# A change to a kernel

A Trainium2 kernel in raw Bass. Each change is traced through the code before it is run; then its result is given, and at the end why.

## The inputs

From the reference program:

~~~python
kernel_name = 'mk_gnn_ffn_d1_gnn_r32_7790d2'
~~~

The reference program's inputs, by name, type and shape:

~~~text
x: float32 [3125, 256]
src: int32 [50000]
dst: int32 [50000]
edge_attr_4: float32 [50000, 4]
edge_attr_8: float32 [50000, 8]
node_vec1: float32 [3125, 1]
L0_gnn_W_sc0: float32 [64, 64]
L0_gnn_W_sc1: float32 [64, 64]
L0_gnn_W_lin1_0: float32 [64, 64]
L0_gnn_W_lin1_1: float32 [64, 64]
L0_gnn_fc_w0: float32 [8, 64]
L0_gnn_fc_w1: float32 [64, 256]
L0_gnn_W_lin2_0: float32 [128, 64]
L0_gnn_W_lin2_1: float32 [128, 64]
L0_ffn_Wr: float32 [256, 8]
L0_ffn_W1s: float32 [256, 1024]
L0_ffn_b1s: float32 [1024]
L0_ffn_W2s: float32 [1024, 256]
L0_ffn_b2s: float32 [256]
L0_ffn_W1p: float32 [8, 256, 1024]
L0_ffn_b1p: float32 [8, 1024]
L0_ffn_W2p: float32 [8, 1024, 256]
L0_ffn_b2p: float32 [8, 256]
~~~

## The kernel

This version passes the check below. Parts that the changes do not touch are left out, as marked.

~~~python
from contextlib import ExitStack
import numpy as np
import concourse.bass as bass
from concourse import mybir
ALU = mybir.AluOpType
ACT = mybir.ActivationFunctionType
F32 = mybir.dt.float32
F32R = mybir.dt.float32r
I32 = mybir.dt.int32
AX_X = mybir.AxisListType.X
P = 128
NODES, FEAT, EDGES = 3125, 256, 50000
MUL, NB, RN, NUM_NEIGH = 64, 8, 64, 16.0
HID, EXPERTS = 1024, 8
EPS = 1e-5
NT = -(-NODES // P)
NPAD = NT * P
GROUP = 5
# ... lines 19 to 26 left out
TOK = 256
SUB = TOK // P
LEAST = 3
TILES = 2 * NPAD // TOK + 2 + LEAST * (EXPERTS - 2)
PIECES = 8
PLACES = (TILES + 2) * SUB
SLOTS = P * PLACES
KC = FEAT // P
FC = HID // P
SH = GROUP * P
SHH = SH // 2
WW = KC * HID + FC * FEAT
# ... lines 39 to 46 left out
def gnn_moe_kernel(nc, x, src_t, dst_t, dst_w, sh_t, ele_t, z_t, w_sc0, w_sc1, w_l0, w_l1, fc0, fc1, w_20, w_21,
# ... lines 48 to 56 left out
    with ExitStack() as whole:
# ... lines 58 to 63 left out
        counts_i = keep("counts_i", [1, 2 * EXPERTS + 1], I32)
        pos_i = keep("pos_i", [P, NT, 2], I32)
        meta_i = keep("meta_i", [P, NT, 2, 2], I32)
        logits = keep("logits", [P, NT, EXPERTS])
# ... lines 68 to 70 left out
        b1_sb = keep("x_b1", [P, EXPERTS + 1, FC])
# ... lines 72 to 96 left out
def chain_of(eng, sem):
    done = [0]
    def link(ins):
        done[0] += 1
        ins.then_inc(sem, 1)
        eng.wait_ge(sem, done[0])
    return link
def node_block(nc, v):
# ... lines 105 to 112 left out
    with ExitStack() as ctx:
# ... lines 114 to 275 left out
        def _(act):
# ... lines 277 to 303 left out
            def group(h, q, more):
# ... lines 305 to 313 left out
                first = act.snap(g * GROUP) if more else g * GROUP
                act.wait_ge(h_ready, (g + 1) * GROUP)
                act.dma_start(h_tab.rearrange("(t p) f -> p t f", p=P)[:, at(first, GROUP), :],
                              x_sb[:, at(first, GROUP), :]).then_inc(h_out, 16)
# ... lines 318 to 361 left out
def edge_block(nc, v):
# ... lines 363 to 373 left out
    with ExitStack() as ctx:
# ... lines 375 to 488 left out
        def _(dve):
# ... lines 490 to 521 left out
            with dve.Fori(0, R) as r:
# ... lines 523 to 546 left out
                def turn_of(r, k, q, last=False):
                    j = k * TURN + 2 + q
                    add_y(r, j - 2, q % 2)
                    if not last:
# ... lines 551 to 606 left out
def update_block(nc, v):
# ... lines 608 to 612 left out
    with ExitStack() as ctx:
# ... lines 614 to 620 left out
        wr = sb("u_wr", [P, KC, EXPERTS])
# ... lines 622 to 632 left out
        scoresT = sb("u_scoresT", [EXPERTS, 2, P])
# ... lines 634 to 653 left out
        def _(sp):
# ... lines 655 to 674 left out
            def store_rows(g, first):
                sp.wait_ge(xn_done, (g + 1) * GROUP)
                for src, dst in ((x_sb[:, at(first, GROUP), :], xnew_d), (xn[:], xn_d)):
                    sp.dma_start(dst[0:NPAD, :].rearrange("(t p) f -> p t f", p=P)[:, at(first, GROUP), :], src
# ... lines 679 to 688 left out
            with sp.Fori(0, NG // 2) as h:
                for q in range(2):
                    first = sp.snap((h * 2 + q + 1) * GROUP)
                    first_col = sp.snap((h * 2 + q) * SH)
                    store_cols(h * 2 + q, q, first_col)
                    store_rows(h * 2 + q + 1, first)
# ... lines 695 to 773 left out
        def _(act):
# ... lines 775 to 795 left out
            def copy_scores(g, q, j):
# ... lines 797 to 799 left out
                nc.scalar.activation(scoresT[:, i, :], psX[i][0:EXPERTS, FEAT:FEAT + P], ACT.Copy
                                     ).then_inc(scores_ready, 1)
            def copy_logits(g, q):
                act.wait_ge(scores_turned, (g + 1) * GROUP + 2)
                nc.scalar.activation(logits[:, at(g * GROUP, GROUP), :].rearrange("p j e -> p (j e)"),
                                     psL[q][:, 0:GROUP * EXPERTS], ACT.Copy).then_inc(logits_done, 1)
# ... lines 806 to 834 left out
        def _(pe):
# ... lines 836 to 838 left out
            def turn(g, q, j):
                t, i = g * GROUP + j, (q + j) % 2
                pe.wait_ge(yT_ready, t + 1)
                for b in range(2):
                    for half in range(2):
                        first = FEAT * b + P * half
                        ins = nc.tensor.transpose(psY[i][:, first:first + P],
                                                  y_sb[:, 2 * t + b, P * half:P * half + P], ident[:])
                ins.then_inc(turned, 1)
            def mix(g, q, j):
# ... lines 849 to 852 left out
                for half in range(2):
                    cols = o[:, 1:3, :] if half == 0 else o[:, 0::3, :]
                    for side in range(2):
                        for b in range(2):
                            first = FEAT * b + P * half + MUL * side
                            ins = nc.tensor.matmul(cols[MUL * b:MUL * (b + 1)], yT[:, i, first:first + MUL],
# ... lines 859 to 867 left out
            def score(g, q, j):
                t, i = g * GROUP + j, (q + j) % 2
                pe.wait_ge(xT_ready, t + 1 + 2)
                for k in range(KC):
                    ins = nc.tensor.matmul(psX[i][0:EXPERTS, FEAT:FEAT + P], wr[:, k, :], xT[:, i, k, :],
                                           start=(k == 0), stop=(k == KC - 1))
                ins.then_inc(scored, 1)
            def turn_scores(g, q, j):
# ... lines 876 to 880 left out
                nc.tensor.transpose(psL[q][:, EXPERTS * j:EXPERTS * (j + 1)], scoresT[:, i, :],
                                    ident[0:EXPERTS, 0:EXPERTS]).then_inc(scores_turned, 1)
# ... lines 883 to 911 left out
def route_steps(nc, v, sb, dve, link, psR, psT):
    logits, pos_i, meta_i, counts_i = v["logits"], v["pos_i"], v["meta_i"], v["counts_i"]
    E = EXPERTS
# ... lines 915 to 1023 left out
def load_w2(eng, raw, w2, e, sem):
    eng.dma_start(raw[:, KC * HID:].rearrange("p (k f) -> p k f", k=FC),
                  w2[at(e)].rearrange("o (k p) f -> p (o k) f", p=P)).then_inc(sem, 16)
def expert_blocks(nc, v):
    with ExitStack() as ctx:
# ... lines 1029 to 1032 left out
        b2_sb = sb("x_b2", [P, EXPERTS + 1, FEAT])
        slot_rows = sb("x_slot_rows", [P, SUB, FEAT])
        slot_index = sb("x_slot_index", [P, SUB], I32)
        meta_all = sb("x_meta_all", [P, TILES + 2, SUB, 2], I32)
# ... lines 1037 to 1051 left out
def down_product(nc, ps, hhi, hlo, whi, wlo, f):
    for n, (h, w) in enumerate(((hhi, whi), (hhi, wlo), (hlo, whi))):
        ins = nc.tensor.matmul(ps, h, w2_part(w, f), start=(f == 0 and n == 0), stop=(f == FC - 1 and n == 2))
    return ins
def shared_block(nc, v):
# ... lines 1057 to 1059 left out
    with ExitStack() as ctx:
        def sb(name, shape, dt=F32):
            return ctx.enter_context(nc.sbuf_tensor(name, shape, dt))
        def pb(name):
            return ctx.enter_context(nc.psum_tensor(name, [P, 512], F32))
        def sem(name):
            return ctx.enter_context(nc.semaphore(name))
        xhi, xlo = v["cols_hi"], v["cols_lo"]
        xnew = sb("s_xnew", [P, GROUP, FEAT])
        hf = [sb(f"s_hf{i}", [P, SHH]) for i in range(4)]
        hhi = sb("s_hhi", [P, FC, SH], F32R)
        hlo = sb("s_hlo", [P, FC, SH], F32R)
        biased = sb("s_biased", [P, 2, FEAT])
        ob = sb("s_ob", [P, GROUP, FEAT])
        TALL = [P, NT, EXPERTS]
        falling = sb("r_falling", [P, EXPERTS])
        token_i = sb("r_token", [P, NT], I32)
        shifted = sb("r_shifted", TALL)
        warm = sb("s_warm", [P, 2])
        expd = sb("r_expd", TALL)
        chosen = sb("r_chosen", TALL)
        psA = [pb(f"s_psA{i}") for i in range(4)]
        psB = [pb(f"s_psB{i}") for i in range(2)]
        psR, psT = pb("r_psR"), pb("r_psT")
        w_in, whi_done, wlo_done = v["w_in"], v["whi_done"], v["wlo_done"]
        b_in, xT_in, xnew_in = sem("s_b_in"), sem("s_xT_in"), sem("s_xnew_in")
        o_out = v["o_out"]
        sent = [sem(f"s_sent{i}") for i in range(2)]
        meta_in, ob_free, send_go = sem("s_meta_in"), sem("s_ob_free"), sem("s_send_go")
        up_done, gelu_done, hhi_done, hlo_done = sem("s_up_done"), sem("s_gelu_done"), sem("s_hhi_done"), sem("s_hlo_done")
        down_done, biased_done, ob_done = sem("s_down_done"), sem("s_biased_done"), sem("s_ob_done")
        whi_part, wlo_part = sem("s_whi_part"), sem("s_wlo_part")
        r_consts, r_step, shift_done, exp_done = sem("r_consts"), sem("r_step"), sem("r_shift_done"), sem("r_exp_done")
        chosen_done, counted, placed = sem("r_chosen_done"), sem("r_counted"), sem("r_placed")
        router = dict(v, falling=falling, token_i=token_i, shifted=shifted, expd=expd, chosen=chosen,
                      shift_done=shift_done, exp_done=exp_done, chosen_done=chosen_done, counted=counted, placed=placed)
        block = ctx.enter_context(nc.Block())
        WP = WW // (NG - 1)
        UP = 2 * FC
        @block.sync
        def _(sp):
            def load_xnew(tile):
                sp.dma_start(xnew[:], xnew_d.rearrange("(t p) f -> p t f", p=P)[:, at(tile, GROUP), :]
                             ).then_inc(xnew_in, 16)
            def store(tile):
                sp.dma_start(out[0:NPAD, :].rearrange("(t p) f -> p t f", p=P)[:, at(tile, GROUP), :], ob[:]
                             ).then_inc(o_out, 16)
            def load_columns(h, col):
                sp.wait_ge(up_done, (h + 1) * UP)
                for i, part in enumerate((xhi, xlo)):
                    sp.dma_start(part[:].bitcast(F32), xT_d[i, :, :, at(col, SH)]).then_inc(xT_in, 16)
            sp.dma_start(b2_sb[:], v["b2"].rearrange("(o e) f -> o e f", o=1).to_broadcast([P, EXPERTS + 1, FEAT])
                         ).then_inc(b_in, 16)
            load_xnew((NG - 1) * GROUP)
            load_w1(sp, raw, w1, 1, w_in)
            load_w2(sp, raw, w2, 1, w_in)
            sp.sem_inc(ob_free, 1)
            load_columns(0, 0)
            sp.wait_ge(ob_done, GROUP + 1)
            store((NG - 1) * GROUP)
            load_xnew(0)
            sp.wait_ge(o_out, 16)
            sp.sem_inc(ob_free, 1)
            with sp.Fori(1, NG - 1) as h:
                col = sp.snap(h * SH)
                tile = sp.snap(h * GROUP)
                before = sp.snap((h - 1) * GROUP)
                load_columns(h, col)
                sp.wait_ge(ob_done, (h + 1) * GROUP + 1)
                store(before)
                load_xnew(tile)
                sp.wait_ge(o_out, (h + 1) * 16)
                sp.sem_inc(ob_free, 1)
            sp.wait_ge(wlo_done, 2)
            load_w1(sp, raw, w1, 2, v["w1_in"])
            load_w2(sp, raw, w2, 2, v["w2_in"])
            sp.wait_ge(ob_done, NT + 1)
            store((NG - 2) * GROUP)
        @block.gpsimd
        def _(pool):
            pool.iota(falling[:], [[-1, EXPERTS]], base=EXPERTS, channel_multiplier=0,
# ... lines 1141 to 1151 stand in the diff
                if t % GROUP == 0 and g > 1:
                    pool.wait_ge(sent[g % 2], 32 * GROUP * (g // 2))
                for k in range(2):
                    turn_of(2 * t + k)
                    pool.sem_inc(send_go, 1)
                    pool.indirect_dma_start(
                        out=slots_d, out_offset=bass.IndirectOffsetOnAxis(ap=pos_i[:, t, k:k + 1], axis=0),
                        in_=meta_i[:, t, k, :], in_offset=None).then_inc(sent[g % 2], 16)
            pool.wait_ge(sent[0], 32 * GROUP * ((NG + 1) // 2))
            pool.wait_ge(sent[1], 32 * GROUP * (NG // 2))
            pool.dma_start(meta_all[:].rearrange("p n m c -> p (n m) c"), slots_d.rearrange("(p n) c -> p n c", p=P)
                           ).then_inc(meta_in, 16)
            pool.wait_ge(meta_in, 16)
            gather_rows(nc, pool, v, 0)
        @block.scalar
        def _(act):
            act.sem_inc(gelu_done, 4)
            nc.scalar.activation(warm[:, 0:1], v["ones"][:, 0:1], ACT.Exp)
            act.wait_ge(shift_done, 1)
            nc.scalar.activation(expd[:], shifted[:], ACT.Exp).then_inc(exp_done, 1)
            nc.scalar.activation(warm[:, 1:2], v["ones"][:, 0:1], ACT.Gelu)
            def hidden(g):
                def high(i):
                    f, half = i // 2, i % 2
                    act.wait_ge(gelu_done, g * UP + i + 1 + 4)
                    if i == 0:
                        act.wait_ge(down_done, g * GROUP + GROUP)
                    nc.scalar.activation(hhi[:, f, SHH * half:SHH * half + SHH], hf[i % 4][:], ACT.Copy
                                         ).then_inc(hhi_done, 1)
                for i in range(UP):
                    act.wait_ge(up_done, g * UP + i + 1)
                    act.wait_ge(hlo_done, g * UP + i + 1)
                    nc.scalar.activation(hf[i % 4][:], psA[i % 4][:, 0:SHH], ACT.Gelu, bias=b1_sb[:, 0, i // 2:i // 2 + 1]
                                         ).then_inc(gelu_done, 1)
                    if i > 0:
                        high(i - 1)
                high(UP - 1)
            with act.Fori(0, NG - 1) as h:
                hidden(h)
                act.wait_ge(w_in, 64)
                part = at(h * WP, WP)
                nc.scalar.activation(whi[1][:, part], raw[:, part], ACT.Copy).then_inc(whi_part, 1)
            hidden(NG - 1)
            act.wait_ge(whi_part, NG - 1)
            act.sem_inc(whi_done, 1)
        @block.vector
        def _(dve):
            link = chain_of(dve, r_step)
            (shift, softmax, best_value, best_expert, choose, gates, counts, doubling, tiles_needed, first_tiles,
             slots, place, DOUBLINGS) = route_steps(nc, router, sb, dve, link, psR, psT)
            def low(g, i):
                f, half = i // 2, i % 2
                cols = slice(SHH * half, SHH * half + SHH)
                dve.wait_ge(hhi_done, g * UP + i + 1)
                nc.vector.tensor_tensor(hlo[:, f, cols], hf[i % 4][:], hhi[:, f, cols].bitcast(F32),
                                        ALU.subtract).then_inc(hlo_done, 1)
            def rows_ready(g):
                dve.wait_ge(xnew_in, 16 * (g + 1))
                if isinstance(g, int):
                    dve.wait_ge(b_in, 16)
                dve.wait_ge(ob_free, g + 1)
            def output(g, j):
                t = g * GROUP + j
                dve.wait_ge(down_done, t + 1 + GROUP)
                nc.vector.tensor_tensor(biased[:, j % 2, :], psB[j % 2][:, 0:FEAT], b2_sb[:, 0, :], ALU.add
                                        ).then_inc(biased_done, 1)
                dve.wait_ge(biased_done, t + 1)
                nc.vector.tensor_tensor(ob[:, j, :], biased[:, j % 2, :], xnew[:, j, :], ALU.add
                                        ).then_inc(ob_done, 1)
            shift()
            dve.sem_inc(hlo_done, 4)
            dve.sem_inc(ob_done, 1)
            for i in range(UP):
                if i == 0:
                    dve.wait_ge(r_consts, 1)
                    softmax()
                    best_value(0)
                low(0, i)
                if i == 2:
                    best_expert(0)
# ... lines 1232 to 1240 left out
            for j in range(GROUP):
# ... lines 1242 to 1254 left out
                output(0, j)
            place()
            with dve.Fori(0, NG - 1) as h:
                g = h + 1
                for i in range(UP):
                    low(g, i)
                rows_ready(g)
                output(g, 0)
# ... lines 1263 to 1266 left out
                for j in range(1, GROUP):
                    output(g, j)
# ... lines 1269 to 1271 left out
        def _(pe):
            pe.sem_inc(down_done, GROUP)
            def up(g, i):
                f, half = i // 2, i % 2
                pe.wait_ge(gelu_done, g * UP + i + 1)
                up_product(nc, psA[i % 4][:, 0:SHH], whi[0], wlo[0],
                           lambda k, half=half: xhi[:, k, SHH * half:SHH * half + SHH],
                           lambda k, half=half: xlo[:, k, SHH * half:SHH * half + SHH], f).then_inc(up_done, 1)
            def down(g, j):
                t = g * GROUP + j
                pe.wait_ge(ob_done, t + 1 if j == 0 else t)
                for f in range(FC):
                    if j == 0:
                        pe.wait_ge(hlo_done, g * UP + 2 * f + 2 + 4)
                    ins = down_product(nc, psB[j % 2][:, 0:FEAT], hhi[:, f, P * j:P * j + P],
                                       hlo[:, f, P * j:P * j + P], whi[0], wlo[0], f)
                ins.then_inc(down_done, 1)
            def count():
                pe.wait_ge(chosen_done, 1)
                flat = chosen[:].rearrange("p t e -> p (t e)")
                nc.tensor.matmul(psR[:, 0:NT * EXPERTS], v["earlier"][:], flat, start=True, stop=True)
                nc.tensor.matmul(psT[:, 0:NT * EXPERTS], v["ones"][:], flat, start=True, stop=True).then_inc(counted, 1)
            for i in range(UP):
                up(0, i)
            count()
            for j in range(GROUP):
                down(0, j)
            with pe.Fori(0, NG - 1) as h:
                g = h + 1
                pe.wait_ge(xT_in, 32 * g)
                for i in range(UP):
                    up(g, i)
                for j in range(GROUP):
                    down(g, j)
# ... lines 1306 to 1309 left out
    ins.then_inc(v["index_set"], 1)
    pool.wait_ge(v["index_set"], s + 1)
    pool.sem_inc(v["gather_go"], 1)
    for m in range(SUB):
        pool.indirect_dma_start(
            out=rows[:, m, :], out_offset=None, in_=v["xn_d"],
            in_offset=bass.IndirectOffsetOnAxis(ap=index[:, m:m + 1], axis=0)).then_inc(v["rows_in"], 16)
def routed_block(nc, v):
    raw, whi, wlo, b1_sb, b2_sb = v["raw"], v["whi"], v["wlo"], v["b1_sb"], v["b2_sb"]
    w1, w2, out, ident, counts_i = (v[k] for k in ("w1", "w2", "out", "ident", "counts_i"))
    rows, meta_all = v["slot_rows"], v["meta_all"]
    with ExitStack() as ctx:
        def sb(name, shape, dt=F32):
            return ctx.enter_context(nc.sbuf_tensor(name, shape, dt))
        def pb(name):
            return ctx.enter_context(nc.psum_tensor(name, [P, 512], F32))
        def sem(name):
            return ctx.enter_context(nc.semaphore(name))
        index = [sb(f"q_index{m}", [P, 1], I32) for m in range(SUB)]
        xhi = sb("q_xhi", [P, 2, KC, TOK], F32R)
        xlo = sb("q_xlo", [P, 2, KC, TOK], F32R)
        hf = [sb(f"q_hf{i}", [P, TOK]) for i in range(FC)]
        hhi = sb("q_hhi", [P, FC, TOK], F32R)
        hlo = sb("q_hlo", [P, FC, TOK], F32R)
        biased = sb("q_biased", [P, SUB, FEAT])
        ob = [sb(f"q_ob{m}", [P, FEAT]) for m in range(SUB)]
        psA = [pb(f"q_psA{i}") for i in range(4)]
        psB = ctx.enter_context(nc.psum_tensor("q_psB", [P, 2, 512 // FEAT, FEAT], F32))
        psX = pb("q_psX")
        rows_in, w1_in, w2_in = v["rows_in"], v["w1_in"], v["w2_in"]
        added, add_go, ob_free = sem("q_added"), sem("q_add_go"), sem("q_ob_free")
        begun, turned, split_go = sem("q_begun"), sem("q_turned"), sem("q_split_go")
        xhi_done, xlo_done = sem("q_xhi_done"), sem("q_xlo_done")
        w1_hi, w1_lo, w2_hi, w2_lo = sem("q_w1_hi"), sem("q_w1_lo"), sem("q_w2_hi"), sem("q_w2_lo")
        up_done, gelu_done, hhi_done, hlo_done = sem("q_up_done"), sem("q_gelu_done"), sem("q_hhi_done"), sem("q_hlo_done")
        down_done, biased_done, ob_done = sem("q_down_done"), sem("q_biased_done"), sem("q_ob_done")
        block = ctx.enter_context(nc.Block())
        HALF_W = PIECES // 2
        def within(value, most=TILES - 1):
            return nc.s_assert_within(value, 0, most, skip_runtime_bounds_check_because=
                                      "the experts' tiles add up to TILES at most")
        def extent(eng, e):
            n = eng.value_load(counts_i[0:1, e:e + 1], min_val=LEAST, max_val=TILES)
            first = eng.value_load(counts_i[0:1, EXPERTS + e:EXPERTS + e + 1], min_val=LEAST * e, max_val=TILES - LEAST)
            return n, first
        def further(eng, n, first, tile):
            with eng.Fori(2, n) as i:
                tile(within(first + i))
        def piece(w, part, n):
            width = WW // PIECES
            return w[:, (part * HALF_W + n) * width:(part * HALF_W + n + 1) * width]
        @block.sync
        def _(sp):
            for e in range(3, EXPERTS + 1):
                sp.wait_ge(w1_lo, (e - 2) * HALF_W)
                load_w1(sp, raw, w1, e, w1_in)
                sp.wait_ge(w2_lo, (e - 2) * HALF_W)
                load_w2(sp, raw, w2, e, w2_in)
        @block.gpsimd
        def _(pool):
            pool.sem_inc(ob_free, 3 * SUB)
            def add(d, m):
                pool.wait_ge(ob_done, d * SUB + m + 1 + 2 * SUB)
                pool.sem_inc(add_go, 1)
                pool.indirect_dma_start(
                    out=out, out_offset=bass.IndirectOffsetOnAxis(ap=index[m][:], axis=0),
                    in_=ob[m][:], in_offset=None, compute_op=ALU.add).then_inc(added, 16)
            def landed(d, m):
                pool.wait_ge(added, (d * SUB + m + 1) * 16)
                pool.sem_inc(ob_free, 1)
            def rows_of(s):
                pool.wait_ge(turned, s)
                gather_rows(nc, pool, v, s)
            all_but_two = pool.value_load(counts_i[0:1, 2 * EXPERTS:2 * EXPERTS + 1], min_val=LEAST * EXPERTS - 2,
                                          max_val=TILES - 2)
            for s in range(1, 4):
                rows_of(s)
            rows_of(4)
            pool.wait_ge(v["o_out"], 16 * NG)
            add(0, 0)
            landed(0, 0)
            add(0, 1)
            with pool.Fori(1, all_but_two) as d:
                rows_of(within(d + 4, TILES + 1))
                landed(d - 1, 1)
                add(d, 0)
                landed(d, 0)
                add(d, 1)
            for d in range(2):
                landed(all_but_two + (d - 1), 1)
                add(all_but_two + d, 0)
                landed(all_but_two + d, 0)
                add(all_but_two + d, 1)
            landed(all_but_two + 1, 1)
            pool.wait_ge(rows_in, (all_but_two + 4) * SUB * 16)
        @block.scalar
        def _(act):
            act.sem_inc(gelu_done, 4)
            def columns(s):
                side = act.snap(s % 2)
                act.wait_ge(turned, s + 1)
                act.wait_ge(xlo_done, s + 1)
                nc.scalar.activation(xhi[:, at(side), :, :].rearrange("p o k n -> p (o k n)"), psX[:, 0:KC * TOK], ACT.Copy
                                     ).then_inc(xhi_done, 1)
            def tile(s, e, after=None):
                for f in range(FC):
                    act.wait_ge(up_done, s * FC + f + 1)
                    act.wait_ge(hlo_done, s * FC + f + 1)
                    nc.scalar.activation(hf[f][:], psA[f % 4][:, 0:TOK], ACT.Gelu, bias=b1_sb[:, e + 1, f:f + 1]
                                         ).then_inc(gelu_done, 1)
                    if f == 1:
                        columns(s + 1)
                    if after is not None and f < HALF_W:
                        after(f)
            columns(0)
            for e in range(EXPERTS):
                n, first = extent(act, e)
                def split_w2(i, e=e, first=first):
                    if i == 0:
                        act.wait_ge(down_done, first + 1)
                        act.wait_ge(w2_in, 16 * e)
                    nc.scalar.activation(piece(whi[(e + 1) % 2], 1, i), piece(raw, 1, i), ACT.Copy).then_inc(w2_hi, 1)
                def split_w1(i, e=e):
                    if i == 0:
                        act.wait_ge(w1_in, 16 * (e + 1))
                    nc.scalar.activation(piece(whi[e % 2], 0, i), piece(raw, 0, i), ACT.Copy).then_inc(w1_hi, 1)
                tile(first, e, split_w2 if e > 0 else None)
                tile(within(first + 1), e, split_w1 if e + 1 < EXPERTS else None)
                act.sem_inc(begun, 1)
                further(act, n, first, lambda s, e=e: tile(s, e))
        @block.vector
        def _(dve):
            dve.sem_inc(hlo_done, FC)
            dve.sem_inc(ob_done, 2 * SUB)
            dve.sem_inc(biased_done, 2 * SUB)
            dve.sem_inc(xlo_done, 1)
            def split_x(s):
                side = dve.snap(s % 2)
                dve.wait_ge(xhi_done, s + 1)
                nc.vector.tensor_tensor(xlo[:, at(side), :, :].rearrange("p o k n -> p (o k n)"), psX[:, 0:KC * TOK],
                                        xhi[:, at(side), :, :].rearrange("p o k n -> p (o k n)").bitcast(F32),
                                        ALU.subtract).then_inc(xlo_done, 1)
            def high(s, f):
                dve.wait_ge(gelu_done, s * FC + f + 1 + 4)
                nc.vector.tensor_copy(hhi[:, f, :], hf[f][:]).then_inc(hhi_done, 1)
            def low(s, f):
                dve.wait_ge(hhi_done, s * FC + f + 1)
                nc.vector.tensor_tensor(hlo[:, f, :], hf[f][:], hhi[:, f, :].bitcast(F32), ALU.subtract
                                        ).then_inc(hlo_done, 1)
            def output(s, e):
                side = dve.snap(s % 2)
                done = within(s - 2)
                dve.wait_ge(ob_free, s * SUB + SUB)
                dve.wait_ge(down_done, s + 1)
                for m in range(SUB):
                    nc.vector.tensor_copy(index[m][:], meta_all[:, at(done), m, 0:1].rearrange("p o c -> p (o c)"))
                    nc.vector.tensor_tensor(biased[:, m, :], psB[:, at(side), m, :].rearrange("p o f -> p (o f)"),
                                            b2_sb[:, e + 1, :], ALU.add).then_inc(biased_done, 1)
                for m in range(SUB):
                    dve.wait_ge(biased_done, s * SUB + m + 1)
# ... lines 1470 to 1476 stand in the diff
                        high(s, f + 1)
# ... lines 1478 to 1483 stand in the diff
                        after(f)
            split_x(0)
            for e in range(EXPERTS):
                n, first = extent(dve, e)
                def split_w2(i, e=e):
                    dve.wait_ge(w2_hi, (e - 1) * HALF_W + i + 1)
                    w = (e + 1) % 2
                    nc.vector.tensor_tensor(piece(wlo[w], 1, i), piece(raw, 1, i), piece(whi[w], 1, i).bitcast(F32),
                                            ALU.subtract).then_inc(w2_lo, 1)
                def split_w1(i, e=e):
                    dve.wait_ge(w1_hi, e * HALF_W + i + 1)
                    w = e % 2
# ... lines 1496 to 1506 stand in the diff
            def turn(s):
                pe.wait_ge(rows_in, (s + 1) * SUB * 16)
                pe.wait_ge(xlo_done, s + 1)
                for k in range(KC):
                    for m in range(SUB):
                        ins = nc.tensor.transpose(psX[:, TOK * k + P * m:TOK * k + P * m + P],
                                                  rows[:, m, P * k:P * k + P],
                                                  ident[:])
                ins.then_inc(turned, 1)
            def down(s, e, f, side, fresh=False):
                h = e % 2
                if fresh and f % 2 == 0:
                    pe.wait_ge(w2_lo, (e - 1) * HALF_W + f // 2 + 1)
                    pe.sem_inc(begun, 1)
                pe.wait_ge(hlo_done, s * FC + f + 1 + FC)
                if f == 0:
                    pe.wait_ge(ob_done, s * SUB + SUB)
                for m in range(SUB):
                    for k, (a, w) in enumerate(((hhi, whi[1 - h]), (hhi, wlo[1 - h]), (hlo, whi[1 - h]))):
                        ins = nc.tensor.matmul(psB[:, at(side), m, :].rearrange("p o f -> p (o f)"),
                                               a[:, f, P * m:P * m + P], w2_part(w, f),
                                               start=(f == 0 and m == 0 and k == 0), stop=(f == FC - 1 and k == 2),
# ... lines 1529 to 1541 stand in the diff
                    pe.wait_ge(gelu_done, s * FC + f + 1)
                    up_product(nc, psA[f % 4][:, 0:TOK], whi[1 - h], wlo[1 - h],
                               lambda k: xhi[:, at(side), k, :].rearrange("p o n -> p (o n)"),
                               lambda k: xlo[:, at(side), k, :].rearrange("p o n -> p (o n)"), f).then_inc(up_done, 1)
                    if f == 1:
                        turn(s + 1)
            pe.sem_inc(down_done, 2)
            turn(0)
            for e in range(EXPERTS):
                n, first = extent(pe, e)
                if e > 0:
                    pe.wait_ge(w1_lo, e * HALF_W)
# ... lines 1554 to 1560 stand in the diff
                down(last, EXPERTS - 1, f, side)
def kernel(**inputs):
    import concourse.bacc as bacc
    from concourse.bass_utils import run_bass_kernel_spmd
    a = {k: np.asarray(v) for k, v in inputs.items()}
    def rows(m, n, mode="constant"):
        return np.pad(m, [(0, n - m.shape[0])] + [(0, 0)] * (m.ndim - 1), mode=mode)
    src = rows(a["src"], EPAD, "edge").reshape(T * C, P).T
    dst = rows(a["dst"], EPAD, "edge")
    sh = rows(a["edge_attr_4"], EPAD).reshape(T, C, P, 4).transpose(2, 0, 1, 3).reshape(P, T * C * 4)
    fc1 = a["L0_gnn_fc_w1"]
    columns = [fc1[:, MUL * k:MUL * (k + 1)] for k in (1, 0, 3, 2)]
    b1 = np.concatenate([a["L0_ffn_b1s"][None], a["L0_ffn_b1p"]]).reshape(EXPERTS + 1, FC, P).transpose(2, 0, 1)
    arrays = {
        "x": rows(a["x"], NPAD),
        "src_t": src,
        "dst_t": dst.reshape(T * C, P).T,
        "dst_w": dst.reshape(T, STEP),
        "sh_t": sh,
        "ele_t": rows(a["edge_attr_8"], EPAD).T,
        "z_t": rows(a["node_vec1"], NPAD).reshape(NT, P).T,
        "w_sc0": a["L0_gnn_W_sc0"],
        "w_sc1": a["L0_gnn_W_sc1"],
        "w_l0": a["L0_gnn_W_lin1_0"],
        "w_l1": a["L0_gnn_W_lin1_1"],
        "fc0": np.tile(a["L0_gnn_fc_w0"], (2, 2)),
        "fc1": np.tile(np.concatenate(columns, axis=1), (2, 1)),
        "w_20": a["L0_gnn_W_lin2_0"],
        "w_21": a["L0_gnn_W_lin2_1"],
        "w_r": a["L0_ffn_Wr"],
        "w1": np.concatenate([a["L0_ffn_W1s"][None], a["L0_ffn_W1p"]]),
        "b1": b1.reshape(P, (EXPERTS + 1) * FC),
        "w2": np.concatenate([a["L0_ffn_W2s"][None], a["L0_ffn_W2p"]]),
        "b2": np.concatenate([a["L0_ffn_b2s"][None], a["L0_ffn_b2p"]]),
    }
    nc = bacc.Bacc("TRN2", target_bir_lowering=False, num_devices=1)
    given, args = {}, {}
    for name, m in arrays.items():
        m = np.ascontiguousarray(m)
        given[f"in_{name}"] = m
        args[name] = nc.dram_tensor(f"in_{name}", m.shape, mybir.dt.from_np(m.dtype), kind="ExternalInput").ap()
    args["out"] = nc.dram_tensor("out_rows", (NPAD + P, FEAT), F32, kind="ExternalOutput").ap()
    gnn_moe_kernel(nc, **args)
    result = run_bass_kernel_spmd(nc, [given], core_ids=[0]).results[0]["out_rows"]
    return result[:NODES]
~~~

## The check

Each version is built for the chip and then run in the instruction-level simulator with its race detector on. The run must end, and the outputs must be finite and agree with the reference within bounds. A version can fail by a data race, a semaphore race, a deadlock, NaN or inf, wrong values, a read of memory that it has not written, or a refusal by the build. The simulator fills memory that was never written with NaN and refuses most reads of bytes that still belong to an earlier tile. The race detector takes semaphore waits and drains, with what follows from them, as order. Queue order serves between TensorE's matmuls and transposes, except in the row-tile case below; on another engine it does not order a compute instruction's write after an earlier compute instruction's read, whatever the distance. It also counts as data races, when nothing orders them, two engines on one PSUM bank and 32-partition quadrant, reads included; two matmuls from different row tiles of one tiling mode into one bank and quadrant; and two Pool instructions in which different Q7 cores both read or both write the same 16 partitions, the cores being counted from each operand's start partition. A wait on an engine's compute instruction covers its earlier compute instructions. Most reads of SBUF or PSUM bytes last written under another tensor's name are refused, padding included.

## Change 1, to the kernel above

~~~diff
--- before.py
+++ after.py
@@ -1141,11 +1141,10 @@
                       allow_small_or_imprecise_dtypes=True)
             pool.iota(token_i[:], [[P, NT]], base=0, channel_multiplier=1).then_inc(r_consts, 1)
             def turn_of(n):
-                g, r = 1 + n // (FC + GROUP), n % (FC + GROUP)
-                if r <= FC:
-                    pool.wait_ge(up_done, g * UP + min(2 * r + 1, UP))
-                else:
-                    pool.wait_ge(down_done, g * GROUP + r - FC + GROUP)
+                points = [(up_done, i, 0) for i in range(1, UP, 2)] + [(up_done, UP, 0)] * 2
+                points += [(down_done, 0, j) for j in (1, 2, 2, 3, 4)]
+                g, (what, i, j) = 1 + n // len(points), points[n % len(points)]
+                pool.wait_ge(what, g * UP + i if j == 0 else g * GROUP + j + GROUP)
             pool.wait_ge(placed, 1)
             for t in range(NT):
                 g = t // GROUP
@@ -1470,7 +1469,7 @@
                     nc.vector.tensor_scalar(ob[m][:], biased[:, m, :],
                                             meta_all[:, at(done), m, 1:2].rearrange("p o c -> p (o c)").bitcast(F32),
                                             None, ALU.mult).then_inc(ob_done, 1)
-            def tile(s, e, done=None, after=None):
+            def tile(s, e, done=None, after=None, early=None, late=None):
                 high(s, 0)
                 for f in range(FC):
                     if f + 1 < FC:
@@ -1478,6 +1477,10 @@
                     low(s, f)
                     if f == 0 and done is not None:
                         output(*done)
+                    if f == 1 and early is not None:
+                        output(*early)
+                    if f == FC - 1 and late is not None:
+                        output(*late)
                     if f == 2:
                         split_x(s + 1)
                     if after is not None and f < HALF_W:
@@ -1496,11 +1499,12 @@
                     nc.vector.tensor_tensor(piece(wlo[w], 0, i), piece(raw, 0, i), piece(whi[w], 0, i).bitcast(F32),
                                             ALU.subtract).then_inc(w1_lo, 1)
                 tile(first, e, (first, e - 1) if e > 0 else None, split_w2 if e > 0 else None)
+                last = e == EXPERTS - 1
                 tile(within(first + 1), e, (within(first + 1), e - 1) if e > 0 else None,
-                     split_w1 if e + 1 < EXPERTS else None)
+                     None if last else split_w1, late=(within(first + 2), e) if last else None)
                 dve.sem_inc(begun, 1)
-                further(dve, n, first, lambda s, e=e: tile(s, e, (s, e)))
-            output(first + n, EXPERTS - 1)
+                further(dve, n, first, lambda s, e=e, last=last:
+                        tile(s, e, None if last else (s, e), early=(within(s + 1, TILES), e) if last else None))
             output(first + n + 1, EXPERTS - 1)
         @block.tensor
         def _(pe):
@@ -1529,13 +1533,16 @@
                                                skip_group_check=True)
                 if f == FC - 1:
                     ins.then_inc(down_done, 1)
-            def tile(s, e, done=None, fresh=False):
+            def tile(s, e, done=None, fresh=False, apart=False):
                 h = e % 2
                 side = pe.snap(s % 2)
                 if done is not None:
                     done_side = pe.snap(done[0] % 2)
+                if apart:
+                    for f in range(FC):
+                        down(*done, f, done_side)
                 for f in range(FC):
-                    if done is not None:
+                    if done is not None and not apart:
                         down(*done, f, done_side, fresh)
                     if f == 0:
                         pe.wait_ge(xlo_done, s + 2)
@@ -1554,7 +1561,7 @@
                     pe.sem_inc(begun, 1)
                 tile(first, e, (within(first - 1), e - 1) if e > 0 else None)
                 tile(within(first + 1), e, (first, e), e > 0)
-                further(pe, n, first, lambda s, e=e: tile(s, e, (within(s - 1), e)))
+                further(pe, n, first, lambda s, e=e: tile(s, e, (within(s - 1), e), apart=e == EXPERTS - 1))
             last = within(first + n - 1)
             side = pe.snap(last % 2)
             for f in range(FC):
~~~

### Trace

1. The diff, hunk by hunk.
 - Hunk 1: Pool's `turn_of(n)` in the shared block takes its waits on `up_done` and `down_done` from a table.
 - Hunk 2: the DVE `tile` gains `early` (an output after `low(s,1)`) and `late` (an output after `low(s,7)`). These touch `ob`, `index`, `biased`, `psB`, `ob_free`, `down_done` and `ob_done`.
 - Hunk 3: for e=7 the second tile gets `late=(first+2)`, the further tiles get `early=(s+1)` instead of `done=(s)`, and `output(first+n)` is dropped at the end.
 - Hunk 4: the PE `tile` gains `apart`, which runs all eight `down` calls before any up product.
 - Hunk 5: the further tiles of e=7 on PE use `apart`.

2. Hunk 1 numbers: FC=8, UP=16, GROUP=5, NT=25, NG=5. The table holds 8+2+5=15 entries and there are 50 turns. Turn 0 waits for `up_done` 17. Turn 14 waits for `down_done` 5+4+5=14. Turn 49 has g=4 and entry 4, so `up_done` 64+9=73, against 80 in the end. All targets are reachable. Could an unseen waiter on `send_go` now starve? The old table had 13 entries per group. At equal PE progress the new one has released at least as many turns (10 against 9 after up 16, 13 against 11 after down 2), so a threshold is met no later. Closed.

3. Coverage of outputs. `output(x)` has `done = within(s - 2)`, so it serves tile x-2. Let T be the total of tiles, so for e=7 first+n=T. Outputs run first and first+1 (with e-1), late first+2, early first+3 to T, then T+1 at the end. Each occurs once, with bias row 8 from first+2 on. `within(s + 1, TILES)` allows T. `first+2` is at most TILES-1, since first is at most TILES-3. Nothing is missing.

4. PSUM and buffers. `psB` is [P,2,2,256] F32, 4 KiB, one bank per side. `output(s+1)` reads side (s-1)%2 after `down_done` s+2, that is after down(s-1), which `apart` issues before up(s,0). The next writer of that side is down(s+1), which waits `ob_done` (s+1)*2+2, met by that same output. Does `high(s,f)` overwrite `hhi` under down(s-1,f)? It waits for gelu(s,f), hence up(s,f), which now follows all of down(s-1); the Trainium skill page on TensorE states that matmuls start and complete in program order. Safe.

5. `biased`, `index` and `ob` are rewritten by the next output. Its wait on `ob_free` implies that Pool saw the adds of the previous output land, and these began after `ob_done`. So the reuse is ordered, provided that the wait is met.

6. When is that wait met? `pool.sem_inc(ob_free, 3 * SUB)` gives 6, and each `landed` gives 1. `dve.wait_ge(ob_free, s * SUB + SUB)` for output(x) needs 2x+2, so 2x-4 landings, the last being landed(x-3,1). In `with pool.Fori(1, all_but_two) as d`, `landed(d - 1, 1)` stands at d=x-2, behind `rows_of(within(d + 4, ...))` = rows_of(x+2). Its `pool.wait_ge(turned, s)` needs `turned` x+2, that is turn(x+1). PE issues turn(x+1) in tile x, after up(x,1). Output(x) thus needs PE to have reached f=1 of tile x.

7. The old placement: output(x) in DVE tile x after low(x,0). PE's down(x-1,0..1) need lows of tile x-1, none of tile x, and `ob_done` 2x, which output(x-1) gave, and up(x,0..1) need `gelu_done`, so turn(x+1) is reached. Numbers: output(3) needs `ob_free` 8, landed(0,1) at d=1, `turned` 5, turn(4) in PE tile 3. Satisfiable.

8. Late placement: x=first+2, in DVE tile first+1 after low 7. PE must reach f=1 of tile first+2. All lows of tile first+1 exist, so the eight downs of `apart` run. Their `ob_done` (first+1)*2+2 is met by output(first+1). `xlo_done` first+4 was given by split_x(first+2) at f=2. Up 0 and up 1 go, then turn(first+3). The rows for it were gathered at d=first-1. Pool goes on and the output is released.

9. Early placement, a middle trip: s with x=s+1, DVE in tile s after low(s,1). PE must reach f=1 of tile s+1. Ups of tile s can all run: ACT gelus need `hlo_done` only from tile s-1, and there are 8 `hf`. Then PE enters tile s+1 with `apart` and starts down(s,0..7). down(s,2) waits `hlo_done` s*8+3+8, but DVE has done only lows 0 and 1 of tile s and stands in output(s+1). So turn(s+2) is never issued, `turned` stays at s+2 where Pool's rows_of(s+3) wants s+3, landed(s-2,1) is not reached, and `ob_free` stays at 2s+2 where DVE wants 2s+4. That is a closed cycle of DVE, Pool and PE.

10. Does the tail of Pool's loop break the cycle? The loop ends at d=T-3. For x=T the landing is landed(T-3,1), after the loop and without a gather. It needs only rows_of(T+1) at d=T-3, so `turned` T+1, turn(T) in PE tile T-1 at f=1, where DVE also is. So the trip s=T-1 is fine. For s=T-2, x=T-1, d=T-3: rows_of(T+1) wants turn(T) in PE tile T-1, behind down(T-2,2). Stuck.

11. Therefore n=3 for the last expert makes a single further trip and runs through. The final output(T+1) needs landings through T-2, which the tail gives without a gather. n=4 or more has the trip s=first+2 ≤ T-2 and hangs. The size of n depends on routing: 3125 tokens with two experts each give 6250 rows, 781 per expert on average before the padding rows are counted, against 3*256=768. The average already asks for 4 tiles; an expert 7 somewhat below average would stay at 3. The input and the lines that compute n are left out.

12. Weighing: no race or wrong index was found. The riskiest new wait is `ob_free` inside the early output, one tile ahead of what Pool's gather order allows. It hangs on every schedule once the last expert needs four tiles, and is harmless at three. The mean load leans slightly toward four. The forecast is a deadlock, with a real remaining chance of a pass.

Verdict before the run: it deadlocks (chance of passing: 40 in 100).

### Result

The version deadlocked.

~~~text
DeadlockException: Deadlock detected!
simulate(): machine quiescent with 17 timeline(s) still parked — deadlock:
  Core 0: PE waits for DVE, DVE waits for PL, PL waits for PE.
  The program has branches, so an instruction said to be still to come may never run.
  Core 0: PE is stuck at I-18575 (Matmult, kernel.py:1530): q_hlo_done (Sem240) is 226 and must be >= 227. DVE I-13654 (TensorTensor, kernel.py:1456) adds 1 on each pass of its loop, and DVE is stuck in that loop at I-13671; 7 more instructions would add to it.
  Core 0: DVE is stuck at I-13671 (RegisterAlu, just before kernel.py:1464): q_ob_free (Sem227) is 57 and must be >= 58. PL I-8672 (EventSemaphore, just after kernel.py:1313) adds 1 on each pass of its loop, and PL is stuck in that loop at I-19201; 6 more instructions wou
~~~

## Why change 1 failed

Another version passed the same check. Against the failing version:

~~~diff
--- before.py
+++ after.py
@@ -1389,8 +1389,8 @@
             landed(0, 0)
             add(0, 1)
             with pool.Fori(1, all_but_two) as d:
+                landed(d - 1, 1)
                 rows_of(within(d + 4, TILES + 1))
-                landed(d - 1, 1)
                 add(d, 0)
                 landed(d, 0)
                 add(d, 1)
~~~

The rule comes from the code: a wait hangs if its increment is queued behind another wait that needs something the waiter does only after the blocked wait.

The message fits s=27. DVE ran `low(27,0)` and `low(27,1)`, so `q_hlo_done` is 8+27*8+2=226. It then entered the early `output(28)`, whose `dve.wait_ge(ob_free, s * SUB + SUB)` needs 58. The value is 57: 6 from the start plus 51 landings, up to `landed(25,0)`.

The 58th count is `landed(25,1)`. In Pool's trip d=26 it stands behind `rows_of(within(d + 4, TILES + 1))`, which waits for `turned` 30. That is `turn(29)`, in PE tile 28 after up 1. With `apart`, all eight downs of tile 27 precede it, and down(27,2) waits for 27*8+2+1+8=227, a low that DVE has not reached.

The same Pool order stands in the original kernel. There output(s) came in tile s and PE interleaved downs with ups, so `turn(s+1)` needed no later low.

The repair puts `landed(d - 1, 1)` before `rows_of(...)`. That landing then depends only on the DMA of `add(25,1)`, whose `ob_done` output(27) already gave. This cures the cycle.

A chip executing these waits would hang too: the Trainium skill's page on debugging hangs lists an unsatisfiable set of semaphore waits as a cause.

The trace in hindsight. The forecast was right. Steps 6 and 9 decided it: the landing queued behind the gather, and the DVE, Pool and PE cycle at the third down.

Step 9 has one false number: "`ob_free` stays at 2s+2". Landings up to `landed(s-2,0)` number 2s-3, which with 6 gives 2s+3, the message's 57 at s=27.

Step 11 rested on an average load, from the two slots per token that the printed code sends, and on left-out lines for n. The result settles that doubt: by the trace's own condition a hang in a further trip needs n of at least 4. Tiles of 3 for the last expert were not run.

To carry over. When an output or other consumer moves a tile earlier, follow its buffer-free semaphore back to the releasing engine and list every wait queued before that increment. Test each against the new position of the waiting engine and of the engine whose work was regrouped.
